# A change to a kernel

A Trainium2 kernel in raw Bass. Each change is traced through the code before it is run; then its result is given, and at the end why.

## The inputs

From the reference program:

~~~python
kernel_name = 'mk_early_fusion_embed_d1_tok_img1024_r4_e29e15'
~~~

The reference program's inputs, by name, type and shape:

~~~text
x: float32 [32, 3, 96, 96]
x_txt: int32 [32, 77]
L0_tok_W: float32 [256, 768]
L0_tok_b: float32 [256]
L0_tok_cls_token: float32 [1, 1, 256]
L0_tok_pos_enc: float32 [1, 37, 256]
L0_txt_tok_emb: float32 [50257, 256]
L0_txt_pos_emb: float32 [5000, 256]
L0_txt_W_in: float32 [4, 1024, 256]
L0_txt_conv_w: float32 [4, 512, 1, 4]
L0_txt_conv_b: float32 [4, 512]
L0_txt_W_B: float32 [4, 64, 512]
L0_txt_W_C: float32 [4, 512, 64]
L0_txt_D_vec: float32 [4, 512]
L0_txt_W_out: float32 [4, 256, 512]
L0_txt_ln_g: float32 [4, 256]
L0_txt_ln_b: float32 [4, 256]
L0_attn_wqk: float32 [256, 128]
L0_attn_bqk: float32 [128]
L0_attn_gamma: float32 [2, 128]
L0_attn_beta: float32 [2, 128]
L0_attn_wv: float32 [256, 256]
L0_attn_bv: float32 [256]
L0_attn_rel_bias: float32 [32]
L0_ffn_w_router: float32 [8, 256]
L0_ffn_w_gate: float32 [8, 512, 256]
L0_ffn_w_up: float32 [8, 512, 256]
L0_ffn_w_down: float32 [8, 256, 512]
L0_ffn_ln_gamma: float32 [256]
L0_ffn_ln_beta: float32 [256]
~~~

## The kernel

This version passes the check below. Parts that the changes do not touch are left out, as marked.

~~~python
from contextlib import ExitStack
import concourse.bass as bass
from concourse import mybir
F32 = mybir.dt.float32
F32R = mybir.dt.float32r
I32 = mybir.dt.int32
U32 = mybir.dt.uint32
ACT = mybir.ActivationFunctionType
ALU = mybir.AluOpType
AX = mybir.AxisListType.X
P = 128
BATCH, TXT, PATCHES = 32, 77, 36
SEQ = 1 + PATCHES + TXT
D = 256
DC = D // P
IN_CH = 768
INNER, STATE, LAYERS = 512, 64, 4
FC = INNER // P
GB = 4
GROUPS = BATCH // GB
GT = GB * TXT
TILE_ROWS = (104, 104, 100)
TILE_AT = (0, 104, 208)
TR = TILE_ROWS[0]
NT = len(TILE_ROWS)
PADT = TXT + 3
PT_SEQS = 3
PT = PT_SEQS * PATCHES
PT_FULL = BATCH // PT_SEQS
PT_TAIL = (BATCH - PT_FULL * PT_SEQS) * PATCHES
QK = 128
GS = GB * SEQ
EXPERTS, FFN = 8, 512
TOKENS = BATCH * SEQ
# ... lines 35 to 57 left out
C_STEPS = C_TOK + BATCH
# ... lines 59 to 68 left out
class Chain:
    def __init__(self, eng, sem, per, iteration):
        self.eng, self.sem, self.base, self.n, self.per = eng, sem, iteration * per, 0, per
# ... lines 72 to 76 left out
    def wait(self, n):
        self.eng.wait_ge(self.sem, self.base + n)
    def done(self):
        assert self.n == self.per, self.n
def wait(eng, sem, value):
    if not (isinstance(value, int) and value <= 0):
        eng.wait_ge(sem, value)
def settled(eng, sem):
    eng.sem_inc(sem, 1)
def text_steps(eng, body, before_last=None):
    for layer in range(LAYERS):
        body(layer, 0)
        body(layer, 1)
        with eng.Fori(2, GROUPS) as g:
# ... lines 91 to 95 left out
def back(layer, g, k):
    if isinstance(g, int) and g < k:
        return layer - 1, g + GROUPS - k
    return layer, g - k
def group_steps(eng, body, pairs):
    body(0, 0)
    body(1, 1)
    with eng.Fori(1, pairs + 1) as pair:
        for k in range(2):
            body(pair * 2 + k, k)
    for g in range(2 * pairs + 2, GROUPS + 2):
        body(g, g % 2)
def has(g):
    return not isinstance(g, int) or 0 <= g < GROUPS
def build(nc, patches, patches_tail, tokens, tok_w, tok_b, cls, pos_enc, tok_emb, pos_emb, w_in, w_b, w_c, w_out,
          small, ln_gb, wqk, wv, bv, rel_bias, w_gate, w_up, w_down, ffn_gb, consts, out):
    ctx = ExitStack()
    with ctx:
        def sb(name, shape, dt=F32):
            return ctx.enter_context(nc.sbuf_tensor(name, shape, dt))
        def sem(name):
            return ctx.enter_context(nc.semaphore(name))
# ... lines 118 to 145 left out
        def part(arena, cols, shape=None, rows=P):
            v = arena[0:rows, at[0]:at[0] + cols]
            at[0] += cols
            assert at[0] <= arena.shape[1], (at[0], arena.shape)
            return v
        at = [0]
        arena_b = sb("arena_b", [P, 11312])
        at[0] = 0
        xin = part(arena_b, FC * GB * PADT).rearrange("p (c b t) -> p c b t", c=FC, b=GB)
        acc = part(arena_b, FC * GT).rearrange("p (c t) -> p c t", c=FC)
# ... lines 156 to 164 stand in the diff
        stats = part(arena_b, NT * 6, rows=TR).rearrange("p (j s) -> p j s", j=NT)
        mv = part(arena_b, NT * 2, rows=TR).rearrange("p (j s) -> p j s", j=NT)
        rstd = part(arena_b, 2 * NT, rows=TR).rearrange("p (k j) -> p k j", k=2)
        x_full = [part(arena_b, GT) for _ in range(DC)]
        one_hot = part(arena_b, BIAS_CUT * 32, rows=SEQ).rearrange("p (i b) -> p i b", b=32)
        tokens_s = sb("tokens_s", [TR, GROUPS * NT], I32)
        arena_c = sb("arena_c", [P, (EXPERTS + SPARE) * ROW])
        padbuf = arena_c[:, :].rearrange("p (k d) -> p k d", d=ROW)
        at[0] = 0
        pos_s = part(arena_c, NT * D, rows=TR).rearrange("p (j d) -> p j d", j=NT)
        gb_s = part(arena_c, LAYERS * 2 * D, rows=TR).rearrange("p (l s d) -> p l s d", l=LAYERS, s=2)
# ... lines 176 to 197 stand in the diff
        at[0] = 0
        wg_s = part(arena_a, DC * EXPERTS * FFN).rearrange("p (c n) -> p c n", c=DC)
        wu_s = part(arena_a, DC * EXPERTS * FFN).rearrange("p (c n) -> p c n", c=DC)
        wd_s = part(arena_a, FC * EXPERTS * D).rearrange("p (c n) -> p c n", c=FC)
        ffn_s = part(arena_a, 2 * D, rows=SEQ).rearrange("p (s d) -> p s d", s=2)
        H2 = BATCH // 2 * D
        h_flat = h_all[:, :, :].rearrange("p b d -> p (b d)")
        at[0] = FC * GB * PADT
        tokw_s = part(arena_b, IN_CH // P * D).rearrange("p (c d) -> p c d", c=IN_CH // P)
        pat = [part(arena_b, IN_CH // P * PT).rearrange("p (c t) -> p c t", c=IN_CH // P) for _ in range(2)]
        pat_out = [h_flat[0:PT, H2 + k * D:H2 + (k + 1) * D] for k in range(2)]
        posb = h_flat[0:PT, H2 + 2 * D:H2 + 3 * D]
        tokb = h_flat[0:PT, H2 + 3 * D:H2 + 4 * D]
        cls_s = h_flat[0:BATCH, H2 + 4 * D:H2 + 5 * D]
        pos0 = h_flat[0:BATCH, H2 + 5 * D:H2 + 6 * D]
        at[0] = 0
# ... lines 214 to 230 left out
        one = [part(arena_b, GB * 8, rows=SEQ).rearrange("p (k e) -> p k e", k=GB) for _ in range(2)]
        both = part(arena_b, GB * 8, rows=SEQ).rearrange("p (k e) -> p k e", k=GB)
        before = part(arena_b, GB * 8, rows=SEQ).rearrange("p (k e) -> p k e", k=GB)
# ... lines 234 to 238 left out
        at[0] = 0
# ... lines 240 to 249 left out
        at[0] = 0
# ... lines 251 to 256 left out
        at[0] = 0
        y12 = [part(arena_a, GB * 2 * D, rows=SEQ).rearrange("p (k d) -> p k d", k=GB) for _ in range(2)]
        y_sum = [part(arena_a, GB * D, rows=SEQ).rearrange("p (k d) -> p k d", k=GB) for _ in range(2)]
        y_n = [part(arena_a, GB * D, rows=SEQ).rearrange("p (k d) -> p k d", k=GB) for _ in range(2)]
        y_st = part(arena_a, GB * 6, rows=SEQ).rearrange("p (k s) -> p k s", k=GB)
        y_mv = [part(arena_a, GB * 2, rows=SEQ).rearrange("p (k s) -> p k s", k=GB) for _ in range(2)]
        y_rs = [part(arena_a, GB * 4, rows=SEQ).rearrange("p (s k) -> p s k", s=4) for _ in range(2)]
        bank = [ctx.enter_context(nc.psum_tensor(f"bank{k}", [P, 512], F32)) for k in range(8)]
        ld_cst = sem("ld_cst")
        ld_text = sem("ld_text")
        ld_text_rest = sem("ld_text_rest")
        ld_win, split_hi, split_lo = sem("ld_win"), sem("split_hi"), sem("split_lo")
        xt_split = sem("xt_split")
        ld_tokw = sem("ld_tokw")
        ld_attn = sem("ld_attn")
        ld_pos, ld_txt_pos = sem("ld_pos"), sem("ld_txt_pos")
        ld_late = sem("ld_late")
        ld_toks = sem("ld_toks")
        ld_pat = [sem(f"ld_pat{k}") for k in range(2)]
# ... lines 276 to 282 left out
        zeroed = sem("zeroed")
        bias_seq = sem("bias_seq")
        emb_ready = [sem(f"emb_ready{k}") for k in range(2)]
        pe_x, act_x = sem("pe_x"), sem("act_x")
        pe_g, act_g = sem("pe_g"), sem("act_g")
# ... lines 288 to 293 stand in the diff
        dve_passed, pool_passed, sp_passed, act_passed = (
            sem("dve_passed"), sem("pool_passed"), sem("sp_passed"), sem("act_passed"))
        a_bn, a_var, m_bn, m_var, m_seq = sem("a_bn"), sem("a_var"), sem("m_bn"), sem("m_var"), sem("m_seq")
        a_stats, a_rstd, a_norm = sem("a_stats"), sem("a_rstd"), sem("a_norm")
        a_tr, a_trc, a_qkm, a_qks, a_qkd = sem("a_tr"), sem("a_trc"), sem("a_qkm"), sem("a_qks"), sem("a_qkd")
# ... lines 299 to 321 left out
        def group_rows(tile, g):
            return tile[:, bass.ds(g * (NT * D), NT * D)].rearrange("p (j d) -> p j d", j=NT)
        N_STEPS = LAYERS * GROUPS
        ZEROED = 8
        ALL_T = 2 * N_STEPS
        pieces = []
        for j in range(NT):
            t = TILE_AT[j]
            while t < TILE_AT[j] + TILE_ROWS[j]:
                b, p = divmod(t, TXT)
                m = min(TXT - p, TILE_AT[j] + TILE_ROWS[j] - t)
# ... lines 333 to 339 stand in the diff
            sp.dma_start(tokw_s[:, :, :], tok_w).then_inc(ld_tokw, 16)
            for k in range(2):
                sp.dma_start(pat[k][:, :, :], patches[k]).then_inc(ld_pat[k], 16)
            sp.dma_start(cst[:, :], consts).then_inc(ld_cst, 16)
            sp.dma_start(sml[:, :], small).then_inc(ld_cst, 16)
# ... lines 345 to 349 left out
            with sp.Fori(0, PT_FULL // 2 - 1) as pair:
                for k in range(2):
                    i = pair * 2 + k
# ... lines 353 to 356 left out
            sp.wait_ge(pat_mm, PT_FULL - 1)
            sp.dma_start(pat[0][:, :, 0:PT_TAIL], patches_tail).then_inc(ld_pat[0], 16)
            store_patches(PT_FULL - 2, 0)
            store_patches(PT_FULL - 1, 1)
            store_patches(PT_FULL, 0, PT_TAIL // PATCHES)
            sp.wait_ge(cls_ready, 1)
            sp.dma_start(seq_b[:, 0, :], cls_s).then_inc(seq_stored[1], 16)
            for dst, src in text_weights:
                sp.dma_start(dst[:, 1:LAYERS], src[:, 1:LAYERS]).then_inc(ld_text_rest, 16)
            sp.wait_ge(seq_stored[0], 16 * (PT_SEQS * (PT_FULL // 2) + PT_TAIL // PATCHES))
# ... lines 367 to 373 stand in the diff
                rows = group_rows(xtok, g)
                for j, r0, m, b, p in pieces:
                    sp.dma_start(seq_b[bass.ds(g * GB + b, 1), 1 + PATCHES + p:1 + PATCHES + p + m, :]
                                 .rearrange("b s d -> (b s) d"), rows[r0:r0 + m, j, :]).then_inc(seq_stored[2], 16)
            def load_fused(g):
                sp.wait_ge(seq_stored[2], g * (16 * PIECES) + 16 * PIECES)
# ... lines 380 to 386 left out
            with sp.Fori(1, GROUPS // 2) as g:
                store_text(g)
                load_fused(g)
            with sp.Fori(GROUPS // 2, GROUPS) as g:
                store_text(g)
            sp.wait_ge(seq_stored[2], 16 * PIECES * GROUPS)
            with sp.Fori(GROUPS // 2, GROUPS) as g:
                load_fused(g)
            sp.dma_start(ffn_s, ffn_gb.partition_broadcast(SEQ)).then_inc(ld_late, 16)
            for dst, src in ((wg_s, w_gate), (wu_s, w_up), (wd_s, w_down)):
                sp.dma_start(dst, src).then_inc(ld_ffn, 16)
# ... lines 398 to 414 left out
            with sp.Fori(1, BLOCKS // 2) as pair:
                for k in range(2):
                    j = pair * 2 + k
# ... lines 418 to 431 left out
        def _(act):
            act.dma_start(tokens_s[:, :], tokens).then_inc(ld_toks, 16)
            act.dma_start(tokb, tok_b.partition_broadcast(PT)).then_inc(ld_pos, 16)
            for q in range(PT_SEQS):
                act.dma_start(posb[q * PATCHES:(q + 1) * PATCHES, :], pos_enc[1:1 + PATCHES, :]).then_inc(ld_pos, 16)
            act.dma_start(cls_s, cls.partition_broadcast(BATCH)).then_inc(ld_pos, 16)
# ... lines 438 to 444 stand in the diff
            act.dma_start(wqk_s[:, :, :], wqk).then_inc(ld_attn, 16)
            act.dma_start(wv_s[:, :, :], wv).then_inc(ld_attn, 16)
            act.dma_start(tab_s[:, :], rel_bias.partition_broadcast(SEQ)).then_inc(ld_attn, 16)
            act.dma_start(bv_s, bv.partition_broadcast(SEQ)).then_inc(ld_attn, 16)
            act.wait_ge(ld_cst, 32)
            def xt_copy(t, g, layer, d):
                act.wait_ge(pe_t, t * 2 + (d + 1))
                wait(act, xt_split, t * 2 + (d - 1))
                hi = xt_hi[:, d, bass.ds(g * GT, GT)]
                if layer < 0:
                    act.activation(x_full[d], bank[7 - d][:, 0:GT], ACT.Copy)
                    act.activation(hi, bank[7 - d][:, 0:GT], ACT.Copy).then_inc(act_xt, 1)
                else:
                    gain, bias = (SML(W_LN + (layer * DC + d) * 2 + k) for k in range(2))
# ... lines 459 to 467 stand in the diff
            with act.Fori(1, GROUPS // 2) as g:
                for d in range(DC):
                    xt_copy(g, g, -1, d)
            split_weights(0)
            with act.Fori(GROUPS // 2, GROUPS) as g:
                for d in range(DC):
                    xt_copy(g, g, -1, d)
            def text_step(layer, g):
                s = layer * GROUPS + g
                lb, gb = back(layer, g, 1)
                lt, gt = back(layer, g, 2)
                sb_, st_ = lb * GROUPS + gb, (lt + 1) * GROUPS + gt
                if layer < LAYERS:
                    for c in range(FC):
                        act.wait_ge(pe_x, s * 4 + (c + 1))
                        wait(act, dve_conv, s * 12)
                        wait(act, act_u, s * 4)
                        act.activation(xin[:, c, :, 3:PADT], bank[c][:, 0:GT].rearrange("p (b t) -> p b t", b=GB), ACT.Copy)
                        act.activation(acc[:, c, :], bank[c][:, 0:GT], ACT.Identity,
                                       bias=SML(W_CB + layer * FC + c), scale=conv_w(layer, c, 3)).then_inc(act_x, 1)
# ... lines 488 to 494 stand in the diff
                        xt_copy(st_, gt, lt, 1)
                    if 0 <= lb < LAYERS:
# ... lines 497 to 502 stand in the diff
                        wait(act, dve_y, s * 4)
                        act.activation(u[:, c, :], acc[:, c, :], ACT.Silu).then_inc(act_u, 1)
                if isinstance(g, int) and g == 1 and layer < LAYERS - 1:
                    split_weights(layer + 1)
            act.wait_ge(zeroed, ZEROED)
# ... lines 508 to 514 left out
            def attn_step(g, k):
                if has(g):
                    for d in range(DC):
                        act.wait_ge(a_tr, g * 2 + (d + 1))
                        wait(act, a_vm, g * 2)
                        act.activation(a_nt[:, d, :], bank[d][:, 0:GS], ACT.Copy).then_inc(a_trc, 1)
                if has(g - 2):
                    for d in range(DC):
                        act.wait_ge(m_tr, (g - 2) * 2 + (d + 1))
                        wait(act, m_lm, g - 2)
                        act.activation(m_t[:, d, :], bank[(6, 0)[d]][:, 0:GS], ACT.Copy).then_inc(m_trc, 1)
# ... lines 526 to 529 left out
                if has(g):
# ... lines 531 to 535 left out
                    act.activation(a_q, a_qk, ACT.Identity, bias=SML(W_QK + 3), scale=SML(W_QK + 1))
                    act.activation(a_k, a_qk, ACT.Identity, bias=SML(W_QK + 4), scale=SML(W_QK + 2))\
                        .then_inc(a_qkd, 1)
                if has(g - 2):
                    act.wait_ge(m_norm, g - 1)
                    act.activation(a_x[k][1][:, :, 0:D], a_x[k][0][:, :, 0:D], ACT.Copy).then_inc(m_row2, 1)
                if has(g):
                    gate_values(g, 0)
                if has(g - 2):
                    act.wait_ge(m_gap, g - 1)
                    act.activation(gap_tanh, gap, ACT.Tanh, scale=0.5).then_inc(m_wt, 1)
# ... lines 547 to 549 left out
            def turn(j, k):
                act.wait_ge(f_tr, j + 1)
                wait(act, f_um, j - 1)
                act.activation(x_gt[k], bank[2][:, 0:DC * P].rearrange("p (c t) -> p c t", c=DC), ACT.Copy)\
# ... lines 554 to 558 left out
            def back_half(j, k):
# ... lines 560 to 562 left out
                act.activation(f_y[k], bank[4 + k][:, 0:D], ACT.Copy, scale=row_wt[:, k:k + 1]).then_inc(f_yc, 1)
# ... lines 564 to 573 left out
            with act.Fori(1, BLOCKS // 2 - 1) as pair:
                expert_step(pair * 2 + 1, 1)
                expert_step(pair * 2 + 2, 0)
# ... lines 577 to 579 left out
            def final_step(g, k):
# ... lines 581 to 585 left out
                if has(g):
                    act.wait_ge(y_rstd, g + 1)
                    wait(act, y_done, g - 1)
                    for b in range(GB):
                        i = act.activation(y_n[k][:, b, :], y_sum[k][:, b, :], ACT.Identity, bias=y_rs[k][:, 3, b:b + 1],
                                           scale=y_rs[k][:, 0, b:b + 1])
# ... lines 592 to 594 left out
        def _(pool):
            pool.wait_ge(ld_toks, 16)
            for g in range(GROUPS):
                wait(pool, emb_ready[g % 2], g // 2 * (16 * NT))
                for j in range(NT):
                    m = TILE_ROWS[j]
                    pool.indirect_dma_start(group_rows(xtok, g)[0:m, j, :], None, tok_emb,
                                            bass.IndirectOffsetOnAxis(ap=tokens_s[0:m, g * NT + j:g * NT + j + 1], axis=0))\
                        .then_inc(emb_ready[g % 2], 16)
                if g == 0:
                    for t in (z, n, mv):
                        pool.memset(t, 1.0).then_inc(zeroed, 1)
            pool.memset(xin, 0.0).then_inc(zeroed, 1)
            pool.memset(decay, 0.95).then_inc(zeroed, 1)
            pool.wait_ge(zeroed, 5)
            pool.memset(decay.rearrange("p (b t) -> p b t", b=GB)[:, :, 0:1], 0.0).then_inc(zeroed, 1)
            pool.memset(minus_half[:, :], -0.5).then_inc(zeroed, 1)
            pool.memset(base_m[:, :], 0.0).then_inc(zeroed, 1)
# ... lines 613 to 618 stand in the diff
            pool.wait_ge(ld_text, 64)
            def text_step(layer, g):
                lt, gt = back(layer, g, 2)
                if 0 <= lt < LAYERS:
                    finish_rows(lt, gt)
                if isinstance(g, int) and g == 1 and layer < LAYERS - 1:
                    split_weights(layer + 1)
            def finish_rows(lt, gt):
# ... lines 627 to 631 left out
                pool.tensor_tensor(rstd[:, 0, :], rstd[:, 1, :], minus_half[0:TR, 0:NT], ALU.pow).then_inc(pool_rstd, 1)
                pool.wait_ge(dve_n, (s + GROUPS) * NT + NT)
                gain = gb_s[:, lt, 0:1, :].broadcast_to([TR, NT, D])
                bias = gb_s[:, lt, 1:2, :].broadcast_to([TR, NT, D])
# ... lines 636 to 638 left out
                if lt < LAYERS - 1:
                    t = s + GROUPS
                    for d in range(DC):
                        pool.wait_ge(act_xt, t * 2 + (d + 1))
                        cols = bass.ds(gt * GT, GT)
                        pool.tensor_tensor(xt_lo[:, d, cols], x_full[d], xt_hi[:, d, cols].bitcast(F32), ALU.subtract)\
# ... lines 645 to 654 left out
            def attn_step(g, k):
                if isinstance(g, int) and g == 0:
# ... lines 657 to 678 left out
            assert BLOCKS // 2 == BATCH
            pool.wait_ge(ld_late, 16)
            with pool.Fori(0, BATCH) as pair:
                for k in range(2):
                    send(pair * 2 + k, k)
                one_h = h_all[:, bass.ds(pair, 1), :]
# ... lines 685 to 705 left out
        def _(pe):
            def patch_tile(i, k, m, turn_):
                pe.wait_ge(ld_pat[k], turn_ * 16 + 16)
                wait(pe, pat_ready, i - 1)
                for c in range(IN_CH // P):
                    mm = pe.matmul(bank[k][0:m, 0:D], pat[k][:, c, 0:m], tokw_s[:, c, :], start=(c == 0),
                                   stop=(c == IN_CH // P - 1))
                mm.then_inc(pat_mm, 1)
            def turn_embedding(g):
                for d in range(DC):
                    pe.wait_ge(dve_n, g * NT + NT)
                    wait(pe, act_xt, g * 2 + (d - 1))
                    for j in range(NT):
                        m = TILE_ROWS[j]
                        mm = pe.transpose(bank[7 - d][:, TILE_AT[j]:TILE_AT[j] + m], n[0:m, j, d * P:(d + 1) * P],
                                          ident[0:m, 0:m])
                    mm.then_inc(pe_t, 1)
            pe.wait_ge(ld_tokw, 16)
            patch_tile(0, 0, PT, 0)
            patch_tile(1, 1, PT, 0)
            pe.wait_ge(ld_cst, 32)
            for i in (2, 3):
                turn_embedding(i - 2)
                patch_tile(i, i % 2, PT, 1)
            with pe.Fori(2, PT_FULL // 2) as pair:
                for k in range(2):
                    turn_embedding(pair * 2 + (k - 2))
                    patch_tile(pair * 2 + k, k, PT, pair)
            patch_tile(PT_FULL, 0, PT_TAIL, PT_FULL // 2)
            def turn(t, d):
                pe.wait_ge(dve_n, t * NT + NT)
                wait(pe, act_xt, t * 2 + d)
                for j in range(NT):
                    m = TILE_ROWS[j]
                    mm = pe.transpose(bank[7][:, TILE_AT[j]:TILE_AT[j] + m], n[0:m, j, d * P:(d + 1) * P],
                                      ident[0:m, 0:m])
                mm.then_inc(pe_t, 1)
            pe.wait_ge(pat_ready, PT_FULL + 1)
            pe.wait_ge(act_xt, 2 * GROUPS)
            pe.wait_ge(ld_text, 64)
            def text_step(layer, g):
                s = layer * GROUPS + g
                lb, gb = back(layer, g, 1)
                lt, gt = back(layer, g, 2)
                sb_, st_ = lb * GROUPS + gb, (lt + 1) * GROUPS + gt
                late = 0 <= lb < LAYERS
                if layer < LAYERS and isinstance(g, int) and g == 0:
                    pe.wait_ge(split_lo, layer + 1)
                if layer == 1 and isinstance(g, int) and g == 0:
                    pe.wait_ge(ld_text_rest, 48)
                def in_product(l, group, c, out_):
                    pairs = [(w, x, d) for d in range(DC) for w, x in ((win_hi, xt_hi), (win_lo, xt_hi), (win_hi, xt_lo))]
                    for i, (w, x, d) in enumerate(pairs):
                        mm = pe.matmul(out_, w[l % 2][:, d, c * P:(c + 1) * P], x[:, d, bass.ds(group * GT, GT)],
                                       start=(i == 0), stop=(i == len(pairs) - 1))
                    return mm
                def gate_product(c, b):
                    in_product(lb, gb, FC + c, bank[b][:, 0:GT]).then_inc(pe_g, 1)
                if layer < LAYERS:
                    pe.wait_ge(xt_split, s * 2 + 2)
                    for c, (q, v) in enumerate(((dve_c, (s - 1) * 4), (act_g, (s - 2) * 4 + 3), (act_g, (s - 1) * 4),
                                                (dve_c, (s - 2) * 4 + 2))):
                        wait(pe, q, v)
                        if isinstance(s, int) and s == 1:
                            pe.wait_ge(act_x, c + 1)
                        in_product(layer, g, c, bank[c][:, 0:GT]).then_inc(pe_x, 1)
                if late:
# ... lines 773 to 779 stand in the diff
                        pe.wait_ge(act_x, s * 4 + 2)
                    gate_product(0, 0)
                    gate_product(1, 1)
                if 0 <= lt < LAYERS - 1:
                    turn(st_, 0)
# ... lines 785 to 798 stand in the diff
                    pe.wait_ge(act_g, sb_ * 4 + 2)
                    gate_product(2, 1)
                    pe.wait_ge(dve_c, sb_ * 4 + 1)
                    gate_product(3, 2)
                    for j in range(NT):
                        m = TILE_ROWS[j]
                        wait(pe, dve_z, (sb_ * 3, (sb_ - 1) * 3 + 2, sb_ * 3 + 1)[j])
                        for c in range(FC):
                            if j == 0:
                                pe.wait_ge(dve_y, sb_ * 4 + (c + 1))
                            mm = pe.matmul(bank[5 + j % 2][0:m, 0:D], yt[:, c, TILE_AT[j]:TILE_AT[j] + m],
                                           wo_s[:, lb, c, :], start=(c == 0), stop=(c == FC - 1))
                        mm.then_inc(pe_o, 1)
            text_steps(pe, text_step)
            pe.wait_ge(ld_attn, 64)
            def values(g, half):
                wait(pe, a_vs, g * 2 + half)
                for b in range(2 * half, 2 * half + 2):
# ... lines 817 to 819 left out
                    mm = pe.matmul(bank[3][0:SEQ, (b % 2) * D:(b % 2 + 1) * D], ones[0:1, :], bv_s[0:1, :], start=False,
                                   stop=True)
                mm.then_inc(a_vm, 1)
            def attended(g, half):
# ... lines 824 to 829 left out
                for b in range(2 * half, 2 * half + 2):
                    mm = pe.matmul(bank[(5, 2)[half]][0:SEQ, (b % 2) * D:(b % 2 + 1) * D], a_w[:, b * SEQ:(b + 1) * SEQ],
                                   a_v[:, b, :], start=True, stop=True)
                mm.then_inc(a_om, 1)
            def turn_routed(g, k, d):
# ... lines 835 to 837 left out
                for b in range(GB):
                    mm = pe.transpose(bank[(6, 0)[d]][:, b * SEQ:(b + 1) * SEQ], a_x[k][0][:, b, d * P:(d + 1) * P],
                                      ident[0:SEQ, 0:SEQ])
                mm.then_inc(m_tr, 1)
            def attn_step(g, k):
                if has(g - 1):
                    pe.wait_ge(a_qkd, g)
                    wait(pe, a_sa, g - 1)
                    for b in range(GB):
                        cut = slice(b * SEQ, (b + 1) * SEQ)
                        mm = pe.matmul(bank[4][0:SEQ, cut], a_k[:, cut], a_q[:, cut], start=True, stop=True)
                    mm.then_inc(a_sm, 1)
                if has(g):
                    pe.wait_ge(a_norm, g + 1)
                    for d in range(DC):
                        wait(pe, a_trc, g * 2 + (d - 1))
                        for b in range(GB):
                            mm = pe.transpose(bank[d][:, b * SEQ:(b + 1) * SEQ], a_n[:, b, d * P:(d + 1) * P],
                                              ident[0:SEQ, 0:SEQ])
                        mm.then_inc(a_tr, 1)
                if has(g):
                    pe.wait_ge(a_trc, g * 2 + 2)
                    wait(pe, a_h2, g * 2 - 2)
                    for d in range(DC):
                        mm = pe.matmul(bank[2][:, 0:GS], wqk_s[:, d, :], a_nt[:, d, :], start=(d == 0),
                                       stop=(d == DC - 1))
                    mm.then_inc(a_qkm, 1)
# ... lines 865 to 869 left out
                if has(g - 2):
                    pe.wait_ge(m_trc, (g - 2) * 2 + 2)
                    wait(pe, m_slot, g - 2)
                    for b in range(GB):
                        for d in range(DC):
                            at_ = W_R + d * EXPERTS
                            mm = pe.matmul(bank[7][0:SEQ, b * 8:(b + 1) * 8], m_t[:, d, b * SEQ:(b + 1) * SEQ],
                                           sml[:, at_:at_ + EXPERTS], start=(d == 0), stop=(d == DC - 1))
                    mm.then_inc(m_lm, 1)
# ... lines 879 to 894 left out
            def turn_block(j, k, turn_):
                pe.wait_ge(x_in[k], turn_ * 16 + 16)
                wait(pe, f_trc, j)
                for d in range(DC):
                    mm = pe.transpose(bank[2][:, d * P:(d + 1) * P], x_g[k][:, d * P:(d + 1) * P], ident)
                mm.then_inc(f_tr, 1)
            def gate_up(j, k):
                e = pe.value_load(expert_i[0:1, bass.ds(j, 1)], min_val=0, max_val=EXPERTS - 1)
                pe.wait_ge(f_trc, j + 1)
                for q, w, sig, free in ((0, wg_s, f_gm, f_silu), (1, wu_s, f_um, f_hh)):
                    wait(pe, free, j)
                    for d in range(DC):
                        mm = pe.matmul(bank[q][:, :], x_gt[k][:, d, :], w[:, d, bass.ds(e * FFN, FFN)], start=(d == 0),
                                       stop=(d == DC - 1))
                    mm.then_inc(sig, 1)
            def turn_hidden(j, k):
                pe.wait_ge(f_hh, j + 1)
                wait(pe, f_htc, j)
                for c in range(FC):
                    mm = pe.transpose(bank[3][:, c * P:(c + 1) * P], f_h[:, c * P:(c + 1) * P], ident)
                mm.then_inc(f_hm, 1)
            def down(j, k):
# ... lines 917 to 919 left out
                for c in range(FC):
                    mm = pe.matmul(bank[4 + k][:, 0:D], f_ht[k][:, c, :], wd_s[:, c, bass.ds(e * D, D)], start=(c == 0),
                                   stop=(c == FC - 1))
                mm.then_inc(f_dm, 1)
# ... lines 924 to 934 left out
            with pe.Fori(1, BLOCKS // 2 - 1) as pair:
                expert_step(pair * 2 + 1, 1, pair + 1)
                expert_step(pair * 2 + 2, 0, pair + 1)
# ... lines 938 to 942 left out
        def _(dve):
# ... lines 944 to 947 left out
            def patch_tile(i, k, m, turn_):
                dve.wait_ge(pat_mm, i + 1)
                wait(dve, seq_stored[k], turn_ * (16 * PT_SEQS))
                dve.tensor_tensor(pat_out[k][0:m, :], bank[k][0:m, 0:D], posb[0:m, :], ALU.add).then_inc(pat_ready, 1)
            def embed(g, k, turn_):
                rows = group_rows(xtok, g)
                dve.wait_ge(emb_ready[k], turn_ * (16 * NT) + 16 * NT)
                wait(dve, pe_t, g * 2)
                cuts = (slice(0, TR), slice(0, 2)), (slice(0, TILE_ROWS[2]), slice(2, 3))
                for (p, j), count in zip(cuts, (2, 1)):
                    dve.tensor_tensor(n[p, j, :], rows[p, j, :], pos_s[p, j, :], ALU.add).then_inc(dve_n, count)
                dve.wait_ge(dve_n, g * NT + NT)
                for p, j in cuts:
                    i = dve.tensor_tensor(rows[p, j, :], rows[p, j, :], pos_s[p, j, :], ALU.add)
                i.then_inc(x_kept, 1)
            def split_input(g):
                cols = bass.ds(g * GT, GT)
                for d in range(DC):
                    dve.wait_ge(act_xt, g * 2 + (d + 1))
                    dve.tensor_tensor(xt_lo[:, d, cols], x_full[d], xt_hi[:, d, cols].bitcast(F32), ALU.subtract)\
                        .then_inc(xt_split, 1)
            patch_tile(0, 0, PT, 0)
            dve.wait_ge(ld_txt_pos, 16 * PIECES)
            dve.wait_ge(zeroed, 3)
            for i in (2, 3):
                embed(i - 2, i % 2, 0)
                patch_tile(i - 1, 1 - i % 2, PT, i // 3)
                split_input(i - 2)
            with dve.Fori(2, PT_FULL // 2) as pair:
                for k in range(2):
                    embed(pair * 2 + (k - 2), k, pair - 1)
                    patch_tile(pair * 2 + (k - 1), 1 - k, PT, pair + (k - 1))
                    split_input(pair * 2 + (k - 2))
            patch_tile(PT_FULL - 1, 1, PT, PT_FULL // 2 - 1)
            patch_tile(PT_FULL, 0, PT_TAIL, PT_FULL // 2)
            dve.wait_ge(zeroed, ZEROED)
            bias_chain = Chain(dve, bias_seq, 3 * 3 + 1, 0)
            def bias_part(third):
                c = bias_chain
                cut = slice(third * BIAS_CUT, (third + 1) * BIAS_CUT)
                numbers = cst[0:SEQ, C_B32:C_B32 + 32].unsqueeze(1).broadcast_to([SEQ, BIAS_CUT, 32])
                bucket = cst[0:SEQ, C_BUCKET + cut.start:C_BUCKET + cut.stop].unsqueeze(2)\
                    .broadcast_to([SEQ, BIAS_CUT, 32])
                if third:
                    c.wait(c.n)
                else:
                    dve.wait_ge(ld_attn, 64)
                v = c.inc(dve.tensor_tensor(one_hot, bucket, numbers, ALU.is_equal))
                c.wait(v)
                v = c.inc(dve.tensor_tensor(one_hot, one_hot, tab_s[:, :].unsqueeze(1).broadcast_to([SEQ, BIAS_CUT, 32]),
                                            ALU.mult))
                c.wait(v)
                v = c.inc(dve.tensor_reduce(bias_t[:, cut], one_hot, AX, ALU.add))
                if third == 2:
                    c.wait(v)
                    c.inc(dve.tensor_scalar(bias_t[:, :], bias_t[:, :], QK ** 0.5 / LAP_STD, -LAP_MU / LAP_STD,
                                            ALU.mult, ALU.add))
                    c.done()
            def text_step(layer, g):
                s = layer * GROUPS + g
                lb, gb = back(layer, g, 1)
                lt, gt = back(layer, g, 2)
                sb_, st_ = lb * GROUPS + gb, lt * GROUPS + gt
                late = 0 <= lb < LAYERS
                if 0 <= lt < LAYERS:
                    rows = group_rows(xtok, gt)
                    dve.wait_ge(x_kept, st_ + 1)
                    for j in range(NT):
                        m = TILE_ROWS[j]
                        dve.wait_ge(pe_o, st_ * 3 + (j + 1))
                        dve.tensor_tensor(z[0:m, j, :], bank[5 + j % 2][0:m, 0:D], rows[0:m, j, :], ALU.add)\
                            .then_inc(dve_z, 1)
                    for j in range(NT):
# ... lines 1021 to 1024 left out
                    for j in range(NT):
# ... lines 1026 to 1030 left out
                if layer < LAYERS:
                    taps(layer, s, (2,), 0)
                if 0 <= lt < LAYERS:
                    dve.wait_ge(pool_rstd, st_ + 1)
                    dve.wait_ge(dve_stats, st_ + 1)
                    idx = st_ + GROUPS
                    dve.wait_ge(pe_t, idx * 2 if lt < LAYERS - 1 else ALL_T)
                    dve.wait_ge(x_kept, idx)
                    for j in range(NT):
                        m = TILE_ROWS[j]
                        dve.tensor_scalar(n[0:m, j, :], z[0:m, j, :], mv[0:m, j, 0:1], rstd[0:m, 0, j:j + 1],
# ... lines 1042 to 1051 stand in the diff
                        dve.wait_ge(pe_b, sb_ + 1)
                        dve.scalar_tensor_tensor(u[:, c, :], u[:, c, :], SML(W_D + lb * FC + c),
                                                 bank[(2, 3, 4, 0)[c]][:, 0:GT], ALU.mult, ALU.add).then_inc(dve_c, 1)
                    for c in range(FC):
                        dve.wait_ge(dve_c, sb_ * 4 + (c + 1))
                        dve.wait_ge(act_g, sb_ * 4 + (c + 1))
                        wait(dve, pe_o, sb_ * 3)
                        dve.tensor_tensor(yt[:, c, :], u[:, c, :], sg[:, c, :], ALU.mult).then_inc(dve_y, 1)
                if layer < LAYERS:
# ... lines 1061 to 1070 stand in the diff
                            dve.wait_ge(dve_conv, s * 12 + (v - 3))
                        a = acc[:, c, :].rearrange("p (b t) -> p b t", b=GB)
                        dve.scalar_tensor_tensor(a, xin[:, c, :, tap:tap + TXT], conv_w(layer, c, tap), a,
                                                 ALU.mult, ALU.add).then_inc(dve_conv, 1)
                        v += 1
            rows_of = lambda g: h_all[:, bass.ds(g * GB, GB), :]
            def norm_stats(src, st, mv_, chain, stats_sem):
                for b in range(GB):
                    settled(dve, dve_passed)
                    v = chain.inc(dve.bn_stats(st[:, b, :], src[:, b, :]))
# ... lines 1081 to 1088 left out
            def norm_ahead(g):
# ... lines 1090 to 1093 left out
                for b in range(GB):
                    i = dve.tensor_scalar(a_n[:, b, :], h[:, b, :], a_mv[:, b, 0:1], a_rs[:, 0, b:b + 1],
                                          ALU.subtract, ALU.mult)
# ... lines 1097 to 1123 left out
            def routed_norm(g, k):
# ... lines 1125 to 1128 left out
                for b in range(GB):
                    i = dve.tensor_scalar(a_x[k][0][:, b, 0:D], h[:, b, :], m_mv[:, b, 0:1], m_rs[:, 0, b:b + 1],
                                          ALU.subtract, ALU.mult)
                i.then_inc(m_norm, 1)
            def choose(g, chain):
# ... lines 1134 to 1144 left out
                dve.tensor_tensor(gap, top[:, :, 0], top[:, :, 1], ALU.subtract).then_inc(m_gap, 1)
# ... lines 1146 to 1182 left out
            def attn_step(g, k):
# ... lines 1184 to 1199 left out
                if isinstance(g, int) and g == 1:
# ... lines 1201 to 1263 left out
            with dve.Fori(1, BLOCKS // 2) as pair:
                for k in range(2):
                    hidden(pair * 2 + k, k)
                    destinations(pair * 2 + k, k)
                    hidden_turned(pair * 2 + k, k)
            def final_step(g, k):
                if has(g):
                    if isinstance(g, int):
# ... lines 1272 to 1282 left out
            dve.wait_ge(h2b, BATCH)
            group_steps(dve, final_step, GROUPS // 2 - 1)
def constants():
# ... lines 1286 to 1302 left out
    c[:, C_TOK:C_TOK + BATCH] = 2 * (np.arange(BATCH) * SEQ + p)
# ... lines 1304 to 1307 left out
def kernel(**inputs):
# ... lines 1309 to 1312 left out
    rows = lambda w, chunks: w.reshape(chunks, P, -1).transpose(1, 0, 2)
    x = a["x"].reshape(BATCH, 3, 6, 16, 6, 16).transpose(1, 3, 5, 0, 2, 4).reshape(IN_CH // P, P, BATCH * PATCHES)
    full = PT_FULL * PT
    patches = x[:, :, :full].reshape(IN_CH // P, P, PT_FULL, PT).transpose(2, 1, 0, 3)
    tail = x[:, :, full:].transpose(1, 0, 2)
    toks = a["x_txt"].reshape(GROUPS, GT)
    tokens = np.zeros((TR, GROUPS * NT), np.int32)
    for j, (t, m) in enumerate(zip(TILE_AT, TILE_ROWS)):
        tokens[:m, j::NT] = toks[:, t:t + m].T
    per_layer = lambda w, chunks: np.stack([rows(w[l].T, chunks) for l in range(LAYERS)], 1)
# ... lines 1323 to 1332 left out
    experts = lambda w, chunks: w.transpose(2, 0, 1).reshape(chunks, P, -1).transpose(1, 0, 2)
    arrays = {
# ... lines 1335 to 1337 left out
        "pos_emb": a["L0_txt_pos_emb"], "w_in": per_layer(a["L0_txt_W_in"], DC),
        "w_b": per_layer(a["L0_txt_W_B"], FC), "w_c": a["L0_txt_W_C"].transpose(2, 0, 1),
        "w_out": per_layer(a["L0_txt_W_out"], FC), "small": small,
# ... lines 1341 to 1350 left out
    aps.append(nc.dram_tensor("out_0", (BATCH, SEQ, D), F32, kind="ExternalOutput").ap())
# ... lines 1352 to 1354 left out
~~~

## The check

Each version is built for the chip and then run in the instruction-level simulator with its race detector on. The run must end, and the outputs must be finite and agree with the reference within bounds. A version can fail by a data race, a semaphore race, a deadlock, NaN or inf, wrong values, a read of memory that it has not written, or a refusal by the build. The simulator fills memory that was never written with NaN and refuses most reads of bytes that still belong to an earlier tile.

## Change 1, to the kernel above

~~~diff
--- before.py
+++ after.py
@@ -156,9 +156,9 @@
         u = part(arena_b, FC * GT).rearrange("p (c t) -> p c t", c=FC)
         sg = part(arena_b, FC * GT).rearrange("p (c t) -> p c t", c=FC)
         yt = part(arena_b, FC * GT).rearrange("p (c t) -> p c t", c=FC)
-        bu = part(arena_b, GT, rows=STATE)
-        hs = part(arena_b, GT, rows=STATE)
-        decay = part(arena_b, GT, rows=STATE)
+        bu = part(arena_b, GT)
+        hs = part(arena_b, GT)
+        decay = part(arena_b, GT)
         z = part(arena_b, NT * D, rows=TR).rearrange("p (j d) -> p j d", j=NT)
         n = part(arena_b, NT * D, rows=TR).rearrange("p (j d) -> p j d", j=NT)
         ng = part(arena_b, NT * D, rows=TR).rearrange("p (j d) -> p j d", j=NT)
@@ -176,22 +176,25 @@
         with ExitStack() as text_memory:
             def text_sb(name, shape, dt=F32):
                 return text_memory.enter_context(nc.sbuf_tensor(name, shape, dt))
-            TEXT_COLS = GROUPS * NT * D + LAYERS * (FC * STATE + INNER + FC * D)
+            TEXT_COLS = GROUPS * NT * D + LAYERS * (FC * P + FC * D)
             text_a = text_sb("text_a", [P, TEXT_COLS])
             at[0] = 0
             xtok = part(text_a, GROUPS * NT * D, rows=TR)
-            wb_s = part(text_a, LAYERS * FC * STATE).rearrange("p (l c n) -> p l c n", l=LAYERS, c=FC)
-            wc_s = part(text_a, LAYERS * INNER, rows=STATE).rearrange("p (l n) -> p l n", l=LAYERS)
+            wb_s = part(text_a, LAYERS * FC * P).rearrange("p (l c n) -> p l c n", l=LAYERS, c=FC)
             wo_s = part(text_a, LAYERS * FC * D).rearrange("p (l c n) -> p l c n", l=LAYERS, c=FC)
             xt_hi = text_sb("xt_hi", [P, DC, BATCH * TXT], F32R)
             xt_lo = text_sb("xt_lo", [P, DC, BATCH * TXT], F32R)
+            hs_hi = text_sb("hs_hi", [P, GT], F32R)
+            hs_lo = text_sb("hs_lo", [P, GT], F32R)
+            wc_halves = [text_sb(f"wc_halves{k}", [P, INNER], F32R) for k in range(2)]
+            wc_raw = text_sb("wc_raw", [P, INNER])
             win_raw = text_sb("win_raw", [P, DC, 2 * INNER])
             win_hi, win_lo = [], []
             for k in range(2):
                 win_hi.append(text_sb(f"win_hi{k}", [P, DC, 2 * INNER], F32R))
                 win_lo.append(text_sb(f"win_lo{k}", [P, DC, 2 * INNER], F32R))
         FFN_COLS = DC * EXPERTS * FFN * 2 + FC * EXPERTS * D + 2 * D
-        BEFORE_WIN = TEXT_COLS + 2 * DC * BATCH * TXT + DC * 2 * INNER
+        BEFORE_WIN = TEXT_COLS + 2 * DC * BATCH * TXT + 2 * GT + 3 * INNER + DC * 2 * INNER
         assert FFN_COLS <= BEFORE_WIN
         arena_a = sb("arena_a", [P, BEFORE_WIN])
         h_all = sb("h_all", [SEQ, BATCH, D])
@@ -288,6 +291,7 @@
         pe_b, act_b = sem("pe_b"), sem("act_b")
         pe_c, dve_c, dve_y = sem("pe_c"), sem("dve_c"), sem("dve_y")
         dve_scan, act_u, dve_conv = sem("dve_scan"), sem("act_u"), sem("dve_conv")
+        act_hs, dve_hs = sem("act_hs"), sem("dve_hs")
         pe_o, dve_z, dve_bn, dve_stats = sem("pe_o"), sem("dve_z"), sem("dve_bn"), sem("dve_stats")
         pool_var, pool_rstd, dve_n = sem("pool_var"), sem("pool_rstd"), sem("dve_n")
         pe_t, act_xt, pool_ng, x_kept = sem("pe_t"), sem("act_xt"), sem("pool_ng"), sem("x_kept")
@@ -333,7 +337,11 @@
                 pieces.append((j, t - TILE_AT[j], m, b, p))
                 t += m
         PIECES = len(pieces)
-        text_weights = ((wb_s, w_b), (wc_s, w_c), (wo_s, w_out))
+        text_weights = ((wb_s[:, :, :, 0:STATE], w_b), (wb_s[:, :, :, STATE:P], w_b), (wo_s, w_out))
+        def load_layer(eng, layer):
+            for dst, src in ((win_raw[:, :, :], w_in[:, layer]), (wc_raw[0:STATE, :], w_c[:, layer]),
+                             (wc_raw[STATE:P, :], w_c[:, layer])):
+                eng.dma_start(dst, src).then_inc(ld_win, 16)
         block = ctx.enter_context(nc.Block())
         @block.sync
         def _(sp):
@@ -367,7 +375,7 @@
             sp.wait_ge(seq_stored[1], 16 * (PT_SEQS * (PT_FULL // 2) + 1))
             for layer in range(1, LAYERS):
                 sp.wait_ge(split_lo, layer)
-                sp.dma_start(win_raw[:, :, :], w_in[:, layer]).then_inc(ld_win, 16)
+                load_layer(sp, layer)
             def store_text(g):
                 sp.wait_ge(x_kept, g + (LAYERS * GROUPS + 1))
                 settled(sp, sp_passed)
@@ -438,7 +446,7 @@
             act.dma_start(pos0, pos_enc[0].partition_broadcast(BATCH)).then_inc(ld_pos, 16)
             for j, r0, m, b, p in pieces:
                 act.dma_start(pos_s[r0:r0 + m, j, :], pos_emb[p:p + m, :]).then_inc(ld_txt_pos, 16)
-            act.dma_start(win_raw[:, :, :], w_in[:, 0]).then_inc(ld_win, 16)
+            load_layer(act, 0)
             for dst, src in text_weights:
                 act.dma_start(dst[:, 0:1], src[:, 0:1]).then_inc(ld_text, 16)
             act.dma_start(gb_s[:, :, :, :], ln_gb.partition_broadcast(TR)).then_inc(ld_text, 16)
@@ -459,9 +467,10 @@
                     act.activation(x_full[d], bank[7][:, 0:GT], ACT.Identity, bias=bias, scale=gain)
                     act.activation(hi, bank[7][:, 0:GT], ACT.Identity, bias=bias, scale=gain).then_inc(act_xt, 1)
             def split_weights(layer):
-                act.wait_ge(ld_win, 16 * (layer + 1))
+                act.wait_ge(ld_win, 48 * (layer + 1))
                 if layer >= 2:
                     act.wait_ge(pe_g, (layer - 1) * GROUPS * FC)
+                act.activation(wc_halves[layer % 2][:, :], wc_raw[:, :], ACT.Copy)
                 act.activation(win_hi[layer % 2][:, :, :], win_raw[:, :, :], ACT.Copy).then_inc(split_hi, 1)
             for d in range(DC):
                 xt_copy(0, 0, -1, d)
@@ -488,7 +497,7 @@
                 if 0 <= lb < LAYERS:
                     act.wait_ge(pe_b, sb_ + 1)
                     wait(act, dve_scan, sb_)
-                    act.activation(bu, bank[4][0:STATE, 0:GT], ACT.Copy, scale=0.05).then_inc(act_b, 1)
+                    act.activation(bu, bank[4][:, 0:GT], ACT.Copy, scale=0.05).then_inc(act_b, 1)
                 for c in range(FC):
                     if c == 2 and 0 <= lt < LAYERS - 1:
                         xt_copy(st_, gt, lt, 0)
@@ -497,6 +506,10 @@
                         act.wait_ge(pe_g, sb_ * 4 + (c + 1))
                         wait(act, dve_y, sb_ * 4)
                         act.activation(sg[:, c, :], bank[(0, 1, 1, 2)[c]][:, 0:GT], ACT.Silu).then_inc(act_g, 1)
+                    if 0 <= lb < LAYERS and c == 0:
+                        act.wait_ge(dve_scan, sb_ + 1)
+                        wait(act, pe_c, sb_ * 4)
+                        act.activation(hs_hi[:, :], hs, ACT.Copy).then_inc(act_hs, 1)
                 if layer < LAYERS:
                     for c in range(FC):
                         act.wait_ge(dve_conv, s * 12 + (9 + c))
@@ -613,6 +626,8 @@
             pool.wait_ge(zeroed, ZEROED)
             def split_weights(layer):
                 pool.wait_ge(split_hi, layer + 1)
+                w_c_lo = wc_halves[layer % 2][STATE:P, :]
+                pool.tensor_tensor(w_c_lo, wc_raw[STATE:P, :], w_c_lo.bitcast(F32), ALU.subtract)
                 pool.tensor_tensor(win_lo[layer % 2][:, :, :], win_raw[:, :, :], win_hi[layer % 2][:, :, :].bitcast(F32),
                                    ALU.subtract).then_inc(split_lo, 1)
             split_weights(0)
@@ -773,7 +788,7 @@
                     for c in range(FC):
                         pe.wait_ge(act_u, sb_ * 4 + (c + 1))
                         wait(pe, dve_c, (sb_ - 1) * 4 + 3)
-                        mm = pe.matmul(bank[4][0:STATE, 0:GT], wb_s[:, lb, c, :], u[:, c, :], start=(c == 0),
+                        mm = pe.matmul(bank[4][:, 0:GT], wb_s[:, lb, c, :], u[:, c, :], start=(c == 0),
                                        stop=(c == FC - 1))
                     mm.then_inc(pe_b, 1)
                     if layer < LAYERS:
@@ -785,14 +800,18 @@
                 if late:
                     if layer < LAYERS:
                         pe.wait_ge(act_x, s * 4 + 4)
-                    pe.wait_ge(dve_scan, sb_ + 1)
+                    pe.wait_ge(act_hs, sb_ + 1)
                     for c, b in enumerate((2, 3, 4, 0)):
                         if c == 2:
                             pe.wait_ge(act_b, sb_ + 1)
                         if c == 3:
                             pe.wait_ge(act_g, sb_ * 4 + 1)
-                        pe.matmul(bank[b][:, 0:GT], wc_s[:, lb, c * P:(c + 1) * P], hs, start=True, stop=True)\
-                            .then_inc(pe_c, 1)
+                        pe.matmul(bank[b][:, 0:GT], wc_halves[lb % 2][:, c * P:(c + 1) * P], hs_hi[:, :],
+                                  start=True, stop=False)
+                    pe.wait_ge(dve_hs, sb_ + 1)
+                    for c, b in enumerate((2, 3, 4, 0)):
+                        pe.matmul(bank[b][:, 0:GT], wc_halves[lb % 2][0:STATE, c * P:(c + 1) * P], hs_lo[0:STATE, :],
+                                  start=False, stop=True).then_inc(pe_c, 1)
                 if 0 <= lt < LAYERS - 1:
                     turn(st_, 1)
                 if late:
@@ -1042,10 +1061,17 @@
                                           ALU.subtract, ALU.mult).then_inc(dve_n, 1)
                 if late:
                     dve.wait_ge(act_b, sb_ + 1)
-                    wait(dve, pe_c, sb_ * 4)
+                    wait(dve, act_hs, sb_)
                     dve.tensor_tensor_scan(hs, decay, bu, 0.0, ALU.mult, ALU.add).then_inc(dve_scan, 1)
                 if layer < LAYERS:
-                    taps(layer, s, (1,), 4)
+                    taps(layer, s, (1,), 4, (0, 1))
+                if late:
+                    dve.wait_ge(act_hs, sb_ + 1)
+                    wait(dve, pe_c, sb_ * 4)
+                    dve.tensor_tensor(hs_lo[0:STATE, :], hs[0:STATE, :], hs_hi[0:STATE, :].bitcast(F32), ALU.subtract)\
+                        .then_inc(dve_hs, 1)
+                if layer < LAYERS:
+                    taps(layer, s, (1,), 6, (2, 3))
                 if late:
                     for c in range(FC):
                         dve.wait_ge(pe_c, sb_ * 4 + (c + 1))
@@ -1061,10 +1087,10 @@
                     taps(layer, s, (0,), 8)
                 if isinstance(g, int) and g == 1 and 1 <= layer < LAYERS:
                     bias_part(layer - 1)
-            def taps(layer, s, which, first):
+            def taps(layer, s, which, first, chunks=range(FC)):
                 v = first
                 for tap in which:
-                    for c in range(FC):
+                    for c in chunks:
                         if v < 4:
                             dve.wait_ge(act_x, s * 4 + (c + 1))
                         else:
~~~

### Trace

1. Hunks in order.
 - `bu`, `hs`, `decay`: 64 to 128 rows, same columns of `arena_b`.
 - Text memory: `wc_s` leaves, `wb_s` widens to P columns; `hs_hi`, `hs_lo`, two `wc_halves` and `wc_raw` arrive; `BEFORE_WIN` changes.
 - Semaphores `act_hs`, `dve_hs`.
 - `text_weights` and `load_layer`: three DMAs per layer on `ld_win`, from SP and ACT.
 - ACT: `split_weights` waits 48 per layer and copies `wc_halves`; `bu` reads all of bank 4; new `hs_hi` copy.
 - Pool: lower-half subtraction into `wc_halves`.
 - PE: B product to 128 rows; C product in two passes on banks 2, 3, 4, 0.
 - DVE: scan wait changed, `hs_lo` subtraction, `taps` split by chunk.

2. Do layouts still agree? `TEXT_COLS` = 6144 + 4*(512+1024) = 12288, against 13312 before. `BEFORE_WIN` = 12288 + 9856 + 616 + 1536 + 2048 = 26344, against 25216. The tensors ahead of `win_hi` sum to the same: 12288, 4928 twice, 308 twice, 512 three times, 2048. So `h_all` (8192 columns) still lies exactly over the four split weights (4*2048), and the upper half holding `posb` and `pat_out` still meets only `win_hi1` and `win_lo1`. `FFN_COLS` = 25088 fits.

3. Is there space? Growth is 1128 columns, 4512 bytes. `arena_a`, `h_all` and `arena_b` give 105376 + 32768 + 45248 = 183392 bytes; the constants giving `arena_c` and other tensors are left out, so no total can be formed. Nothing printed shows an overflow.

4. Do the new rows of `decay` collide with early patch data? `tokw_s` and `pat` take columns 1280 to 4112 of `arena_b`; `bu` begins at 1280 + 4*1232 = 6208. There is no collision, and both decay memsets now cover 128 rows before `ZEROED`.

5. Are all weight bytes written and counted? `wb_s` is filled by two column halves, so `ld_text` is three weights plus `gb_s`, 64, matching its waits; `ld_text_rest` is 48. `w_c[:, layer]` is [64, 512], loaded into both halves of `wc_raw`. Layer 0 brings `ld_win` to 48, layer 3 to 192, matching `48 * (layer + 1)`. A later layer is issued only after `split_lo`, so no later DMA can fill an earlier count; the Trainium skill's DMA page warns of exactly that filling.

6. Can `wc_raw` be reloaded while still read? ACT reads it before the `win_hi` copy that raises `split_hi`, on a FIFO queue. Pool waits `split_hi`, subtracts rows 64:128, then performs the subtraction carrying `split_lo`. Each core serves the same partitions in both instructions, and the second one needs all eight cores to finish. The unincremented first subtraction is thus behind `split_lo`, which SP awaits. In place, `w_c_lo` becomes raw minus hi elementwise, all in SBUF.

7. Can `wc_halves` be overwritten under PE? Layer 2 waits `pe_g` at 32. Gate 3 of layer 0's last group comes after that group's C products on PE, and matmuls complete in program order. Layer 3 waits 64 likewise. PE's first use of a layer follows `split_lo, layer + 1`, taken at g == 0.

8. Is the arithmetic intended? Duplicated `wb_s` makes both halves of bank 4, `bu` and `hs` equal. The first pass, K = 128, gives Whi*Hhi + Wlo*Hhi; the second, K = 64, adds Whi*Hlo. The missing Wlo*Hlo is the same omission `in_product` makes. Rows 64:128 of `hs_lo` are never read.

9. Does leaving four groups open break PSUM? Each has its own bank. The Trainium skill's PSUM page says a first flag clears a whole bank per quadrant; between passes PE issues nothing else, so no bits are cleared. Bank 4's `bu` read ends by `act_b` before c == 2; bank 0's gate read ends by `act_g` at c == 3; banks 2 and 3 keep `act_x, s * 4 + 4`. `pe_c` rises only on second-pass matmuls, four per group, so DVE reads finished sums. The wider next B product still waits `dve_c, (sb_ - 1) * 4 + 3`, covering DVE's bank 4 read over all quadrants.

10. Is the `hs` chain ordered? For sb = 0: the scan brings `dve_scan` to 1, ACT copies and brings `act_hs` to 1, DVE waits 1 and subtracts. That wait also covers DVE's own read after write of `hs`, which VectorE's drain alone would not. For sb = 9: the scan waits `act_hs` 9, so ACT has finished reading the old `hs`; DVE's old read is over too, since DVE has waited `pe_c` 36 in the group before, and those increments followed `dve_hs` 9. ACT waits `pe_c` 36 before rewriting `hs_hi`; those increments followed `dve_hs` 9, so the old DVE read is also over. `hs_lo` waits the same 36. For sb = 31 the numbers are 31, 32 and 124, with no changed shape. The removed PE wait on `dve_scan` is implied by `act_hs`.

11. Can the new handoff deadlock? PE gives gates 0 and 1 and `turn(st_, 0)` before `act_hs`. ACT reaches the `hs_hi` copy after gate 0, needing only this scan, prior `dve_y` and prior `pe_c`. DVE issues the scan after `n`, which serves `turn(st_, 0)`, and emits `dve_hs` before waiting on this group's `pe_c`. `turn(st_, 1)` needs ACT's c == 2 copy, which needs gate 1 and turn 0, both already issued. No cycle appears.

12. Does splitting `taps` break its count? First 4 with chunks 0 and 1 uses v = 4, 5, waiting s*12+1 and +2; first 6 with chunks 2 and 3 waits +3 and +4. Eight increments precede tap 0 at first 8, as before.

13. Are operands legal? Scan inputs all start at partition 0; `hs_lo` inputs too. The pool inputs start at 64 and touch no PSUM. The new matmuls use F32R on both sides, and 308 columns fit one bank.

14. The riskiest access is the `hs_hi` rewrite, read by both PE and DVE; `wait(act, pe_c, sb_ * 4)` closes it. The residual doubt is the unseen space total. The forecast is a pass.

Verdict before the run: it passes the check (chance of passing: 84 in 100).

### Result

The version failed with a data race.

~~~text
RaceCondition: Serialization hazard (Pool instruction with Q7 core 4 reading SBUF partitions 64-79 then Pool instruction with Q7 core 0 reading SBUF partitions 64-79): the earlier instruction completes at semaphore $126 >= 192 and engine Pool has only waited for $126 >= 144 when the current instruction issues; two Q7 cores both reading, or both writing, the same 16 SBUF partitions at the same time can corrupt data and hang the Pool engine (seen on trn2 hardware). Make the Pool engine wait for the earlier instruction's completion before it issues the current one.
Earlier instruction:
I-2125 :  PL DMACopy out=[dt.float32@text_a_set+5120:[[12288, 100], [1, 256]]] in=[dt.float32@in_tok_emb_set:[[256, 50257], [1, 256]], dt.int32@tokens_s_set+20:[[24, 100], [1, 1]], R[Pool_last_index_2123]] queue=qPoolDynamic mode=Copy oob_is_err=True cce_op=AluOpType.bypass single_packet=False ant_dge_precooked=False  update:S[emb_ready0]+=16
Current instruction:
I-2144 :  PL TensorTensor wait:S[split_hi]>=1 out=[dt.float32r@wc_halves0_set+32768:[[512, 64], [1, 512]]] in=[dt.float32@wc_raw_set+32768:[[512, 64], [1, 512]], dt.float32@wc_halves0_set+32768:[[512, 64], [1, 512]]] op=AluOpType.subtract 
~~~

## Trying a fix

The message pairs the last even gather, `g` 6 with `j` 2 (`tokens_s` column 20, completing at `emb_ready0` 192), with the new subtraction on `wc_raw[STATE:P, :]`. Pool's last wait there was `g // 2 * (16 * NT)` = 144. Pool counts cores from the operand's start partition, so core 0 serves 64-79 in the subtraction, while core 4 serves them in the gather. Step 6 wrongly gives each core the same partitions; the `win_lo` subtraction that follows, from partition 0, clashes likewise, as does earlier Pool work in later layers. The Pool operand must start at 0, which needs no waits. The low weights therefore move to rows 0:64 and the high ones stay in 64:128. The second pass then takes all 128 rows, so `hs_lo` must be filled on all of them.

~~~diff
--- before.py
+++ after.py
@@ -627,6 +627,6 @@
             def split_weights(layer):
                 pool.wait_ge(split_hi, layer + 1)
-                w_c_lo = wc_halves[layer % 2][STATE:P, :]
-                pool.tensor_tensor(w_c_lo, wc_raw[STATE:P, :], w_c_lo.bitcast(F32), ALU.subtract)
+                w_c_lo = wc_halves[layer % 2][0:STATE, :]
+                pool.tensor_tensor(w_c_lo, wc_raw[0:STATE, :], w_c_lo.bitcast(F32), ALU.subtract)
                 pool.tensor_tensor(win_lo[layer % 2][:, :, :], win_raw[:, :, :], win_hi[layer % 2][:, :, :].bitcast(F32),
                                    ALU.subtract).then_inc(split_lo, 1)
@@ -811,5 +811,5 @@
                     pe.wait_ge(dve_hs, sb_ + 1)
                     for c, b in enumerate((2, 3, 4, 0)):
-                        pe.matmul(bank[b][:, 0:GT], wc_halves[lb % 2][0:STATE, c * P:(c + 1) * P], hs_lo[0:STATE, :],
+                        pe.matmul(bank[b][:, 0:GT], wc_halves[lb % 2][:, c * P:(c + 1) * P], hs_lo[:, :],
                                   start=False, stop=True).then_inc(pe_c, 1)
                 if 0 <= lt < LAYERS - 1:
@@ -1069,5 +1069,5 @@
                     dve.wait_ge(act_hs, sb_ + 1)
                     wait(dve, pe_c, sb_ * 4)
-                    dve.tensor_tensor(hs_lo[0:STATE, :], hs[0:STATE, :], hs_hi[0:STATE, :].bitcast(F32), ALU.subtract)\
+                    dve.tensor_tensor(hs_lo[:, :], hs, hs_hi[:, :].bitcast(F32), ALU.subtract)\
                         .then_inc(dve_hs, 1)
                 if layer < LAYERS:
~~~

With every operand of the split starting at partition 0, each Pool core keeps to its own sixteen partitions, so neither the gathers nor the neighbouring subtractions clash. Both passes use K = 128 and give (Wlo + Whi)(Hhi + Hlo), which includes the small term dropped before. No count and no allocation changes. The remaining risk is a fault hidden so far, such as the uncounted first subtraction or the four open groups. A pass is likely. Chance of passing: 84 in 100.

The patched version failed with a data race.

~~~text
RaceCondition: Single-core race (core 0)
WRITE(win_lo0) without proper synchronization with prior op READ(h_all) that updates seq_stored0 to 112, but this WRITE only waited on seq_stored0 >= 48. The prior op is SDMA packets on HWDGE queue of SP (qSPDynamicHW) engines 0,1,2,3,4,5,6,7,8,9,10,11 (#22 on engine 0).
Prior Instruction I-83 :  SP DMACopy out=[dt.float32@seq_set:R[SP_tmp_81][[256, 36], [1, 256]], R64[SP_bcreg1_lo:SP_bcreg1_hi]] in=[dt.float32@h_all_set+4096:[[8192, 36], [1, 256]], R64[SP_bcreg1_lo:SP_bcreg1_hi]] queue=qSPDynamicHW mode=Copy oob_is_err=True cce_op=AluOpType.bypass single_packet=False ant_dge_precooked=True  update:S[seq_stored0]+=16
[cut]
~~~

### A second try, on top of the first

The first fault is gone; one it hid shows. A write to `win_lo0` had waited for `seq_stored0` 48, while an SP store that raises it to 112 still reads `h_all` from column 4096, which is `pat_out[0]`. The message is cut before the write's instruction. `win_lo0` should end where that half begins, and step 2 adds unpadded sizes to say so. `hs_hi` and `hs_lo` take 308 columns each, 1232 bytes, which is 38.5 times 32; every other text tensor is a whole multiple. Likely the allocator rounds each to 1248, so the split weights slip 32 bytes (8 columns) upward, and `win_lo0` enters `pat_out[0]`. A repair can realign them with `h_all`. Widths of 320 columns, 1280 bytes, with `BEFORE_WIN` counting the same, leave no rounding.

~~~diff
--- before.py
+++ after.py
@@ -185,6 +185,7 @@
             xt_hi = text_sb("xt_hi", [P, DC, BATCH * TXT], F32R)
             xt_lo = text_sb("xt_lo", [P, DC, BATCH * TXT], F32R)
-            hs_hi = text_sb("hs_hi", [P, GT], F32R)
-            hs_lo = text_sb("hs_lo", [P, GT], F32R)
+            HS_COLS = 320
+            hs_hi = text_sb("hs_hi", [P, HS_COLS], F32R)[:, 0:GT]
+            hs_lo = text_sb("hs_lo", [P, HS_COLS], F32R)[:, 0:GT]
             wc_halves = [text_sb(f"wc_halves{k}", [P, INNER], F32R) for k in range(2)]
             wc_raw = text_sb("wc_raw", [P, INNER])
@@ -195,5 +196,5 @@
                 win_lo.append(text_sb(f"win_lo{k}", [P, DC, 2 * INNER], F32R))
         FFN_COLS = DC * EXPERTS * FFN * 2 + FC * EXPERTS * D + 2 * D
-        BEFORE_WIN = TEXT_COLS + 2 * DC * BATCH * TXT + 2 * GT + 3 * INNER + DC * 2 * INNER
+        BEFORE_WIN = TEXT_COLS + 2 * DC * BATCH * TXT + 2 * HS_COLS + 3 * INNER + DC * 2 * INNER
         assert FFN_COLS <= BEFORE_WIN
         arena_a = sb("arena_a", [P, BEFORE_WIN])
~~~

`BEFORE_WIN` becomes 26368 columns, 105472 bytes, a multiple of 256 like every tensor ahead of `win_hi0`, so the four split weights again lie exactly under `h_all` and `win_lo0` stays out of `pat_out`. The slices keep 308 columns, so no access changes. The cost is 24 columns, 96 bytes, against a space total that cannot be formed. Later phases have not yet been tested. A pass is likely. Chance of passing: 83 in 100.

The patched version passed the check.

The patched version passes, which ends both reported races; it was not run on a chip. The patch cures both faults without an added wait. The second pass gives up its K = 64 form, and 24 columns are spent. The allocator's 32-byte rounding fits the run but remains inferred. "The Pool operand must start at 0" is too strong: waits for the earlier Pool instructions would also do.

## Why change 1 failed

Two rules decide the case. The first is the message's: two Q7 cores must not both read, or both write, the same 16 partitions at once. The Trainium skill's GPSIMD page supports the missing order: nothing synchronises the cores between consecutive Pool instructions. In the starting kernel the `win_lo` subtraction spans all 128 partitions from 0, so each core keeps its own slice.

The message says the hazard was seen on trn2 hardware, so a chip is at risk.

The second rule is about layout: where nothing orders two uses of reused memory, at least one of them a write, their bytes must be disjoint, with the places of the tensors counted by allocated sizes, rounding included. The starting kernel's text tensors ahead of `win_hi0` were all whole multiples of 32 bytes, so their plain sum was also the place of `h_all`. No semaphore was meant to order `win_lo0` against the patch stores; their disjoint bytes protected both.

The trace in hindsight. Step 6 went wrong: "Each core serves the same partitions in both instructions". That holds only for operands with equal start partitions. `wc_raw[STATE:P, :]` starts at 64 and `win_raw[:, :, :]` at 0, and no wait stands between the two subtractions.

Step 2 went wrong as well: "`h_all` (8192 columns) still lies exactly over the four split weights". It compared sums of columns and did not ask whether 308 columns would be rounded up when allocated.

Step 13 saw the start, "The pool inputs start at 64 and touch no PSUM", and tested only legality. Step 14 named the `hs_hi` rewrite as the riskiest access and the space total as the residual doubt; neither fault lay there.

No step visited the Pool gathers before `split_weights(0)`; step 4 looked only at the `decay` memsets there. The printed gather loop waits `g // 2 * (16 * NT)`, which is 144 for groups 6 and 7, and never their final 192. Counting that against the shifted start would have shown the unordered pair. Group 7's gathers are likewise unawaited by Pool.

To carry over. When a change adds or moves a Pool compute instruction so that its operands start at a nonzero partition, map its Q7 cores from that start and check that a wait or an explicit drain on Pool covers the completion of every earlier Pool instruction, gathers included, in which a different core likewise reads, or likewise writes, the same 16 partitions. Check in the same way that a later Pool instruction, such as one that starts at partition 0 again, waits for it. When it adds or resizes tensors in memory that is reused, compare the layouts by allocated sizes, rounding included.
